# A change to a kernel

A Trainium2 kernel in raw Bass. Each change is traced through the code before it is run; then its result is given, and at the end why.

## The inputs

From the reference program:

~~~python
kernel_name = 'mk_adj_preln_d4_adj_512_728a98'
~~~

The reference program's inputs, by name, type and shape:

~~~text
x: float32 [128, 128, 512]
adj: int32 [128, 128, 128]
L0_gnn_W: float32 [512, 512]
L0_gnn_a1: float32 [512, 1]
L0_gnn_a2: float32 [512, 1]
L1_gnn_W1: float32 [512, 1024]
L1_gnn_att_src1: float32 [4, 256]
L1_gnn_att_dst1: float32 [4, 256]
L1_gnn_b1: float32 [1024]
L1_gnn_W2: float32 [1024, 512]
L1_gnn_att_src2: float32 [1, 512]
L1_gnn_att_dst2: float32 [1, 512]
L1_gnn_b2: float32 [512]
L2_gnn_attn_w_src: float32 [512]
L2_gnn_attn_w_dst: float32 [512]
L2_gnn_attn_b: float32 [1]
L3_gnn_W_proj: float32 [512, 512]
L3_gnn_W_att: float32 [8, 128]
L3_gnn_b_att: float32 [8]
~~~

## The kernel

This version passes the check below. Parts that the changes do not touch are left out, as marked.

~~~python
from contextlib import ExitStack
import concourse.bass as bass
from concourse import mybir
ALU = mybir.AluOpType
ACT = mybir.ActivationFunctionType
AX_X = mybir.AxisListType.X
F32 = mybir.dt.float32
F32R = mybir.dt.float32r
BF16 = mybir.dt.bfloat16
I32 = mybir.dt.int32
P = 128
SKEW = 6
UNROLL = 6
PEELED = SKEW + 2
SLOPE = 0.2
BIG = 5.0e9
EPS = 1e-5
class Graph:
    def __init__(self, turn, skew):
        self.turn, self.skew = turn, skew
        self.offset = turn.step - skew
    @property
    def live(self):
        return self.turn.loop is not None or 0 <= self.offset < self.turn.graphs
    def slot(self, ring):
        return self.offset % ring
    def made(self, back=0):
        return self.turn.value(UNROLL, self.offset + 1 - back)
    def turns_of(self, ring, each, back=0):
        return self.turn.value(UNROLL // ring * each, ((self.offset - back) // ring + 1) * each)
    def index(self):
        return self.turn.value(UNROLL, self.offset)
class Turn:
    def __init__(self, eng, graphs, step, loop=None, kept=None):
        self.eng, self.graphs, self.step, self.loop, self.kept = eng, graphs, step, loop, kept
    def graph(self, skew):
        return Graph(self, skew)
    def value(self, scale, add):
        if self.loop is None:
            return max(0, add)
        if (scale, add) not in self.kept:
            self.kept[scale, add] = self.eng.snap(self.loop * scale + add)
        return self.kept[scale, add]
def run_turns(eng, graphs, turn_body, before=0):
    turns = graphs + SKEW
    loops = (graphs - PEELED) // UNROLL
    for n in range(PEELED):
        turn_body(Turn(eng, graphs, n))
    if loops > 1:
        with eng.Fori(0, loops) as loop:
            kept = {}
            for j in range(UNROLL):
                turn_body(Turn(eng, graphs, PEELED + j, loop, kept))
    else:
        loops = 0
    for n in range(PEELED + loops * UNROLL, turns):
        turn_body(Turn(eng, graphs, n))
def build(nc, x, adj, a0_w, a0_a1, a0_a2, w1, att_src1, att_dst1, b1, w2, att_src2, att_dst2, b2,
          attn_src, attn_dst, attn_b, w_proj, w_att, b_att, ident_in, out):
    G, N, D = x.shape
# ... lines 61 to 65 left out
    C = D // P
# ... lines 67 to 72 left out
    HB = H3 // 2
    KA = K3 + 1
    NMIN = 96
    assert E1 % 6 == 0 and B1 <= 512
    with ExitStack() as ctx:
        def sb(name, shape, dt=F32):
            return ctx.enter_context(nc.sbuf_tensor(name, shape, dt))
        def psum(name, shape):
            return ctx.enter_context(nc.psum_tensor(name, shape, F32))
        sems = {}
        def sem(name):
            if name not in sems:
                sems[name] = ctx.enter_context(nc.semaphore(name))
            return sems[name]
# ... lines 87 to 100 left out
        t_row = {0: sb("t_row0", [P, D]), 2: sb("t_row2", [P, D])}
        attn_b_all = sb("attn_b_all", [P, 1])
        b_att_all = sb("b_att_all", [P, H3])
        XR, MR, X1R, X3R, OR = 3, 6, 3, 2, 2
        x_in = sb("x_in", [P, XR, D])
        adj_in = sb("adj_in", [P, XR, P], I32)
        mask = sb("mask", [P, MR, P], BF16)
        mask_loop = sb("mask_loop", [P, MR, P], BF16)
        x1 = sb("x1", [P, X1R, D])
        x2 = sb("x2", [P, D])
        x3 = sb("x3", [P, X3R, D])
        out_sb = sb("out_sb", [P, OR, D])
        h = [sb(f"h{i}", [P, D]) for i in range(4)]
        bn = [sb(f"bn{i}", [P, 6]) for i in range(4)]
        mv = [sb(f"mv{i}", [P, 2]) for i in range(4)]
        rs = [sb(f"rs{i}", [P, 3]) for i in range(4)]
        st = {i: sb(f"st{i}", [P, 2]) for i in (0, 2)}
        product = sb("product", [P, 2, D])
        one = ("L0", "L1b", "L2")
        nl1 = {k: sb(f"nl_{k}", [P, 2, P]) for k in one}
        nm1 = {k: sb(f"nm_{k}", [P, 1]) for k in one}
        p1 = {k: sb(f"p_{k}", [P, P]) for k in one}
        pT1 = {k: sb(f"pT_{k}", [P, P]) for k in one}
        sum1 = {k: sb(f"sum_{k}", [P, 2]) for k in one}
        hT_hi = {k: sb(f"hT_hi{k}", [P, D], F32R) for k in (1, 3)}
        hT_lo = {k: sb(f"hT_lo{k}", [P, D], F32R) for k in (1, 3)}
        xl = sb("xl", [P, E1])
        nlB = sb("nlB", [P, 2, H1, P])
        nmB = sb("nmB", [P, H1])
        dB = sb("dB", [P, H1, P])
# ... lines 131 to 146 left out
        bank_a = psum("bank_a", [P, 512])
        bank_b = psum("bank_b", [P, 3, 512])
        bank_c = psum("bank_c", [P, 2, 512])
        bank_e = psum("bank_e", [P, 2, 512])
# ... lines 151 to 170 left out
        def _(sp):
            consts_in, w_in = sem("consts_in"), [sem("w_in0"), sem("w_in1")]
            def row(src):
                return src.rearrange("(a n) -> a n", a=1)
            sp.dma_start(ident[:], ident_in).then_inc(consts_in, 16)
            for dst, src in (
                (att1[1][:, 0:D1], row(att_src1.rearrange("h f -> (h f)"))),
                (att1[0][:, 0:D1], row(att_dst1.rearrange("h f -> (h f)"))),
                (att2[1], att_src2), (att2[0], att_dst2),
                (b1_row[:, 0:D1], row(b1)), (b2_row[:, 0:D], row(b2)),
                (s_row[2][:], row(attn_src)), (t_row[2][:], row(attn_dst)),
                (attn_b_all[:], row(attn_b)), (b_att_all[:], row(b_att)),
            ):
                sp.dma_start(dst, src.to_broadcast([P, src.shape[1]])).then_inc(consts_in, 16)
            for i in range(2):
                src = w_att[:, i * K3:(i + 1) * K3].rearrange("(a h) k -> a h k", a=1)
                sp.dma_start(att3[i].rearrange("p (h k) -> p h k", h=H3),
                             src.to_broadcast([P, H3, K3])).then_inc(consts_in, 16)
            sp.dma_start(st3[:, 0, 0:C], a0_a1.rearrange("(p c) a -> p (c a)", p=P)).then_inc(consts_in, 16)
            sp.dma_start(st3[:, 1, 0:C], a0_a2.rearrange("(p c) a -> p (c a)", p=P)).then_inc(consts_in, 16)
            for c in range(C):
                dst = (x3[:, c, :] if c < 2 else out_sb[:, c - 2, :])
                sp.dma_start(dst, a0_w.rearrange("(p c) f -> c p f", p=P)[c]).then_inc(consts_in, 16)
            for n, (kind, c) in enumerate(w_chunks):
                if n >= 2:
                    sp.wait_ge(sem("w_split"), n - 1)
                sp.dma_start(stage[n % 2][:, 0:w_cols[kind]], w_dram[kind][c]).then_inc(w_in[n % 2], 16)
            sp.wait_ge(sem("w_split"), len(w_chunks))
            def load(g):
                s = g.slot(XR)
                sp.wait_ge(sem("x1_made"), g.made(XR))
                sp.wait_ge(sem("mask_made"), g.made(XR))
                sp.dma_start(x_in[:, s, :], x[g.index()]).then_inc(sem(f"x_loaded{s}"), 16)
                sp.dma_start(adj_in[:, s, :], adj[g.index()]).then_inc(sem(f"x_loaded{s}"), 16)
            def store(g):
                s = g.slot(OR)
                sp.wait_ge(sem("out_made"), g.made())
                sp.dma_start(out[g.index()], out_sb[:, s, :]).then_inc(sem(f"out_stored{s}"), 16)
            def turn(t):
                if t.graph(0).live:
                    load(t.graph(0))
                if t.graph(6).live:
                    store(t.graph(6))
            run_turns(sp, G, turn)
            for s in range(OR):
                sp.wait_ge(sem(f"out_stored{s}"), 16 * len(range(s, G, OR)))
        @block.tensor
        def _(pe):
            mm = nc.tensor.matmul
            pe.wait_ge(sem("consts_in"), 16 * CONSTS)
            for i in range(2):
                for c in range(C):
                    w = x3[:, c, :] if c < 2 else out_sb[:, c - 2, :]
                    last = mm(bank_e[:, i, :], st3[:, i, c:c + 1].to_broadcast([P, P]), w,
                              start=(c == 0), stop=(c == C - 1))
            last.then_inc(sem("u0_made"), 1)
            pe.wait_ge(sem("setup_done"), 3)
            def masks_and_t(bank, mask_l, mask_r, t_cols):
# ... lines 229 to 234 left out
            def direct(m, heads):
                if heads == 1:
                    return identb[:], m
                return identb[:], m.rearrange("p (a n) -> p a n", a=1).to_broadcast([P, heads, P])
            def turned(m, heads):
                if heads == 1:
                    return m, identb[:]
                return m, identb[:].rearrange("p (a n) -> p a n", a=1).to_broadcast([P, heads, P])
            def to_columns(bank, src):
                for c in range(C):
                    last = nc.tensor.transpose(bank[:, c * P:(c + 1) * P], src[:, c * P:(c + 1) * P], ident[:])
                return last
# ... lines 247 to 253 left out
            def turn(t):
                A, B, Cg, Dg, E, Z = [t.graph(k) for k in (1, 2, 3, 4, 5, 6)]
                def turn_exp_L3():
                    if Z.live:
                        for i in range(2):
                            pe.wait_ge(sem(f"L3_exp{i}"), Z.made())
                            for k in range(HB):
                                head = i * HB + k
                                last = nc.tensor.transpose(bank_e[:, i, k * P:(k + 1) * P], pE[:, head, :], ident[:])
                            last.then_inc(sem(f"L3_turned{i}"), 1)
                def scores_L0():
                    if A.live:
# ... lines 266 to 270 left out
                        m_l, m_r = direct(mask[:, A.slot(MR), :], 1)
                        masks_and_t([bank_a][0], m_l, m_r, [st[0][:, 1:2]]).then_inc(sem("L0_scores"), 1)
                def product_L3():
                    if Z.live:
                        for i in range(2):
                            pe.wait_ge(sem(f"L3_pT{i}"), Z.made())
                            for k in range(HB):
                                head = i * HB + k
                                last = mm(bank_e[:, i, k * KA:k * KA + NMIN], pTE[:, head, :],
                                          xa[:, head * KA:head * KA + NMIN], start=True, stop=True)
                        last.then_inc(sem("L3_out"), 1)
                def turn_h1():
                    if B.live:
                        pe.wait_ge(sem("h_made1"), B.made())
                        pe.wait_ge(sem("L1a_pT"), B.made(1))
                        to_columns(bank_b[:, 2, :], h[1][:]).then_inc(sem("L1a_hT"), 1)
                def turn_exp_L0():
                    if A.live:
                        pe.wait_ge(sem("L0_exp"), A.made())
                        nc.tensor.transpose(bank_a[:, 0:P], p1["L0"][:], ident[:]).then_inc(sem("L0_turned"), 1)
                def project_L1b_first():
                    if Cg.live:
                        if t.loop is None and t.step == 3:
                            pe.wait_ge(sem("w_split"), C + C1)
                        pe.wait_ge(sem("g_lo_first"), Cg.made())
                        pe.wait_ge(sem("x2_made"), Cg.made(1))
                        project([bank_c[:, 0, :], bank_c[:, 1, :]], B2, range(C1 // 2), C1,
                                lambda c: g_hi[:, c, :], lambda c: g_lo[:, c, :], w2_hi, w2_lo)
                def project_L1a():
                    if B.live:
                        if t.loop is None and t.step == 2:
                            pe.wait_ge(sem("w_split"), C)
                        pe.wait_ge(sem("L1a_hT_lo"), B.made())
                        pe.wait_ge(sem("g_made_last"), B.made(1))
                        project([bank_b[:, b, :] for b in range(3)], B1, range(C), C,
                                lambda c: hT_hi[1][:, c * P:(c + 1) * P], lambda c: hT_lo[1][:, c * P:(c + 1) * P],
                                w1_hi, w1_lo).then_inc(sem("L1a_xl"), 1)
                def product_L0():
                    if A.live:
                        pe.wait_ge(sem("L0_pT"), A.made())
                        mm(bank_a[:], pT1["L0"][:], h[0][:], start=True, stop=True).then_inc(sem("L0_out"), 1)
                def turn_h3():
                    if E.live:
                        pe.wait_ge(sem("h_made3"), E.made())
                        pe.wait_ge(sem("out_read"), E.made(1))
                        to_columns(bank_e[:, 0, :], h[3][:]).then_inc(sem("L3_hT"), 1)
                def scores_L1a():
                    if B.live:
                        pe.wait_ge(sem("xl_made"), B.made())
                        m_l, m_r = turned(mask_loop[:, B.slot(MR), :], H1)
                        masks_and_t(bank_b[:, 2, :], m_l, m_r,
                                    [xl[:, D1 + H1 + k:D1 + H1 + k + 1] for k in range(H1)]).then_inc(sem("L1a_scores"), 1)
                def scores_L2():
                    if Dg.live:
                        pe.wait_ge(sem("st_made2"), Dg.made())
                        if A.live:
                            pe.wait_ge(sem("x1_made"), A.made())
                        else:
                            pe.wait_ge(sem("x3_made"), Dg.made(1))
                        m_l, m_r = direct(mask_loop[:, Dg.slot(MR), :], 1)
                        masks_and_t(bank_a, m_l, m_r, [st[2][:, 1:2]]).then_inc(sem("L2_scores"), 1)
                def project_L1b_last():
                    if Cg.live:
                        pe.wait_ge(sem("g_lo_last"), Cg.made())
                        project([bank_c[:, 0, :], bank_c[:, 1, :]], B2, range(C1 // 2, C1), C1,
                                lambda c: g_hi[:, c, :], lambda c: g_lo[:, c, :], w2_hi, w2_lo).then_inc(sem("L1b_xl"), 1)
                def project_L3():
                    if E.live:
                        if t.loop is None and t.step == 5:
                            pe.wait_ge(sem("w_split"), len(w_chunks))
                        pe.wait_ge(sem("L3_hT_lo"), E.made())
                        project([bank_e[:, 0, :], bank_e[:, 1, :]], B3, range(C), C,
                                lambda c: hT_hi[3][:, c * P:(c + 1) * P], lambda c: hT_lo[3][:, c * P:(c + 1) * P],
                                w3_hi, w3_lo).then_inc(sem("L3_xl"), 1)
                def turn_exp_L2():
                    if Dg.live:
                        pe.wait_ge(sem("L2_exp"), Dg.made())
                        nc.tensor.transpose(bank_a[:, 0:P], p1["L2"][:], ident[:]).then_inc(sem("L2_turned"), 1)
                def scores_L1b():
                    if Cg.live:
                        pe.wait_ge(sem("xl2_made"), Cg.made())
                        m_l, m_r = turned(mask_loop[:, Cg.slot(MR), :], 1)
                        masks_and_t(bank_c[:, 0, :], m_l, m_r, [xl2[:, D + 1:D + 2]]).then_inc(sem("L1b_scores"), 1)
                def product_L2():
                    if Dg.live:
                        pe.wait_ge(sem("L2_pT"), Dg.made())
                        mm(bank_a[:], pT1["L2"][:], h[2][:], start=True, stop=True).then_inc(sem("L2_out"), 1)
                def scores3(i):
                    if E.live:
                        pe.wait_ge(sem("xa_made"), E.made())
                        m_l, m_r = direct(mask[:, E.slot(MR), :], HB)
                        masks_and_t(bank_e[:, i, :], m_l, m_r,
                                    [st3[:, 1, i * HB + k:i * HB + k + 1] for k in range(HB)])\
                            .then_inc(sem(f"L3_scores{i}"), 1)
                def turn_prob_L1a():
                    if B.live:
                        pe.wait_ge(sem("L1a_prob"), B.made())
                        for k in range(H1):
                            last = nc.tensor.transpose(bank_b[:, 2, k * P:(k + 1) * P], pB[:, k, :], ident[:])
                        last.then_inc(sem("L1a_turned"), 1)
                def turn_exp_L1b():
                    if Cg.live:
                        pe.wait_ge(sem("L1b_exp"), Cg.made())
                        nc.tensor.transpose(bank_c[:, 0, 0:P], p1["L1b"][:], ident[:]).then_inc(sem("L1b_turned"), 1)
                def product_L1a():
                    if B.live:
                        pe.wait_ge(sem("L1a_pT"), B.made())
                        for c in range(C1):
                            bank, at = c // (C1 // 2), c % (C1 // 2)
                            last = mm(bank_b[:, bank, at * P:(at + 1) * P], xl[:, c * P:(c + 1) * P],
                                      pTB[:, c * P // F1, :], start=(at == 0), stop=(at == C1 // 2 - 1))
                            if at == C1 // 2 - 1:
                                last.then_inc(sem(f"L1a_out{bank}"), 1)
                def product_L1b():
                    if Cg.live:
                        pe.wait_ge(sem("L1b_pT"), Cg.made())
                        mm(bank_c[:, 1, :], pT1["L1b"][:], xl2[:, 0:D], start=True, stop=True)\
                            .then_inc(sem("L1b_out"), 1)
                scores_L0()
                turn_h1()
                project_L1b_first()
                turn_exp_L0()
                turn_exp_L3()
                project_L1a()
                product_L3()
                product_L0()
                turn_h3()
                scores_L1a()
                project_L1b_last()
                scores_L2()
                project_L3()
                scores_L1b()
                turn_exp_L2()
                scores3(0)
                turn_prob_L1a()
                turn_exp_L1b()
                scores3(1)
                product_L1a()
                product_L2()
                product_L1b()
            run_turns(pe, G, turn)
        @block.scalar
        def _(act):
            activation = nc.scalar.activation
            for n, (kind, c) in enumerate(w_chunks):
                hi, lo, cols, (s_at, t_at), heads, att = w_parts(kind)
                act.wait_ge(sem("w_in0" if n % 2 == 0 else "w_in1"), 16 * (n // 2 + 1))
                for to, frm, count in cols:
                    activation(hi[:, c, to:to + count], stage[n % 2][:, frm:frm + count], ACT.Copy)\
                        .then_inc(sem("w_hi"), 1)
                act.wait_ge(sem("ext_made"), n + 1)
                activation(hi[:, c, s_at:s_at + heads], ext[:, n % 2, 0:heads], ACT.Copy).then_inc(sem("w_hi"), 1)
                activation(hi[:, c, t_at:t_at + heads], ext[:, n % 2, 8:8 + heads], ACT.Copy).then_inc(sem("w_hi"), 1)
                if kind == "w2":
                    activation(hi[:, c, D + 2:E2], ext[:, n % 2, 8:10], ACT.Copy, scale=0.0).then_inc(sem("w_hi"), 1)
            def norm(layer, g, free):
                src = {0: x_in[:, g.slot(XR), :], 1: x1[:, g.slot(X1R), :], 2: x2[:], 3: x3[:, g.slot(X3R), :]}[layer]
                act.wait_ge(sem(f"rs_made{layer}"), g.made())
                act.wait_ge(sem(free[0]), g.made(free[1]))
                activation(h[layer][:], src, ACT.Relu, bias=rs[layer][:, 2:3], scale=rs[layer][:, 1:2])\
                    .then_inc(sem(f"h_made{layer}"), 1)
            def exp_one(key, g):
                act.wait_ge(sem(f"{key}_min"), g.made())
                act.wait_ge(sem(f"{key}_turned"), g.made(1))
                act.wait_ge(sem(f"{key}_recip"), g.made(1))
                activation(p1[key][:], nl1[key][:, 1, :], ACT.Exp, bias=nm1[key][:], scale=-1.0,
                           accum_out=sum1[key][:, 0:1]).then_inc(sem(f"{key}_exp"), 1)
            def pT_one(key, g, bank):
                act.wait_ge(sem(f"{key}_turned"), g.made())
                act.wait_ge(sem(f"{key}_out"), g.made(1))
                activation(pT1[key][:], bank, ACT.Copy).then_inc(sem(f"{key}_pT"), 1)
            def turn(t):
                N0, A, B, Cg, Dg, E, Z = [t.graph(k) for k in range(7)]
                def pT_L3():
                    if Z.live:
                        for i in range(2):
                            act.wait_ge(sem(f"L3_turned{i}"), Z.made())
                            act.wait_ge(sem("L3_out"), Z.made(1))
                            activation(pTE[:, i * HB:(i + 1) * HB, :],
                                       bank_e[:, i, :].rearrange("p (k n) -> p k n", k=HB), ACT.Copy)\
                                .then_inc(sem(f"L3_pT{i}"), 1)
                def norm2():
                    if Dg.live:
                        norm(2, Dg, ("L2_out", 1))
                def exp_L0():
                    if A.live:
                        exp_one("L0", A)
                def hT_hi_L1a():
                    if B.live:
                        act.wait_ge(sem("L1a_hT"), B.made())
                        act.wait_ge(sem("L1a_xl"), B.made(1))
                        activation(hT_hi[1][:], bank_b[:, 2, :], ACT.Copy).then_inc(sem("L1a_hT_hi"), 1)
                def pT_L0():
                    if A.live:
                        pT_one("L0", A, bank_a[:, 0:P])
                def hT_hi_L3():
                    if E.live:
                        act.wait_ge(sem("L3_hT"), E.made())
                        act.wait_ge(sem("L3_xl"), E.made(1))
                        activation(hT_hi[3][:], bank_e[:, 0, :], ACT.Copy).then_inc(sem("L3_hT_hi"), 1)
                def norm0():
                    if N0.live:
                        norm(0, N0, ("L0_out", 1))
                def norm1():
                    if A.live:
                        norm(1, A, ("L1a_hT", 1))
                def exp_L2():
                    if Dg.live:
                        exp_one("L2", Dg)
                def pT_L2():
                    if Dg.live:
                        pT_one("L2", Dg, bank_a[:, 0:P])
                def exp_L1a():
                    if B.live:
                        act.wait_ge(sem("L1a_shifted"), B.made())
                        act.wait_ge(sem("L1a_prob"), B.made(1))
                        activation(dB[:], dB[:], ACT.Exp, scale=-1.0).then_inc(sem("L1a_exp"), 1)
                def values_L3():
                    if E.live:
                        act.wait_ge(sem("st3_made"), E.made())
                        act.wait_ge(sem("L3_out"), E.made(1))
                        src = bank_e[:, :, 0:D // 2].rearrange("p b (k n) -> p b k n", k=HB)
                        activation(xa_heads[:, :, 0:K3].rearrange("p (b k) n -> p b k n", b=2), src, ACT.Copy)\
                            .then_inc(sem("xa_made"), 1)
                def exp_L1b():
                    if Cg.live:
                        exp_one("L1b", Cg)
# ... lines 498 to 503 left out
                def pT_L1b():
                    if Cg.live:
                        pT_one("L1b", Cg, bank_c[:, 0, 0:P])
                def norm3():
                    if Dg.live:
                        norm(3, Dg, ("L3_hT", 1))
                def elu_exp(i):
                    if B.live:
                        act.wait_ge(sem(f"L1a_out{i}"), B.made())
                        act.wait_ge(sem(("g_made_first", "g_made_last")[i]), B.made(1))
                        half = slice(i * (C1 // 2), (i + 1) * (C1 // 2))
                        activation(elu[:, half, :], bank_b[:, i, :].rearrange("p (c n) -> p c n", c=C1 // 2),
                                   ACT.Exp).then_inc(sem(f"elu_exp{i}"), 1)
                def g_high(i):
                    if B.live:
                        act.wait_ge(sem(("g_made_first", "g_made_last")[i]), B.made())
                        act.wait_ge(sem("L1b_xl"), B.made(1))
                        half = slice(i * (C1 // 2), (i + 1) * (C1 // 2))
                        activation(g_hi[:, half, :], g1[:, half, :], ACT.Copy).then_inc(sem(f"g_hi{i}"), 1)
                def exp3(i):
                    if E.live:
                        act.wait_ge(sem(f"L3_shifted{i}"), E.made())
                        act.wait_ge(sem(f"L3_turned{i}"), E.made(1))
                        activation(pE[:, i * HB:(i + 1) * HB, :], nlE[:, i * HB:(i + 1) * HB, :], ACT.Exp,
                                   scale=-1.0).then_inc(sem(f"L3_exp{i}"), 1)
                hT_hi_L1a()
                exp_L0()
                norm2()
                pT_L0()
                pT_L3()
                norm0()
                hT_hi_L3()
                norm1()
                exp_L1a()
                exp_L2()
                values_L3()
                pT_L2()
                exp_L1b()
                pT_L1a()
                pT_L1b()
                elu_exp(0)
                elu_exp(1)
                g_high(0)
                g_high(1)
                exp3(0)
                exp3(1)
                norm3()
            run_turns(act, G, turn)
        @block.vector
        def _(dve):
            tt, ts, stt = nc.vector.tensor_tensor, nc.vector.tensor_scalar, nc.vector.scalar_tensor_tensor
            dve.wait_ge(sem("consts_in"), 16 * CONSTS)
            ts(nident[:], ident[:], -1.0, None, ALU.mult).then_inc(sem("setup_done"), 1)
            nc.vector.tensor_copy(identb[:], ident[:]).then_inc(sem("setup_done"), 1)
            ts(offdiag[:], ident[:], -1.0, 1.0, ALU.mult, ALU.add).then_inc(sem("setup_vec"), 1)
            nc.vector.memset(nhalf[:], -0.5).then_inc(sem("setup_vec"), 1)
            ts(att1[0][:, 0:D1], att1[0][:, 0:D1], -1.0, None, ALU.mult).then_inc(sem("setup_vec"), 1)
            ts(att2[0], att2[0], -1.0, None, ALU.mult).then_inc(sem("setup_vec"), 1)
            ts(att3[0], att3[0], -1.0, None, ALU.mult).then_inc(sem("setup_vec"), 1)
            ts(s_row[2][:], s_row[2][:], -1.0, None, ALU.mult).then_inc(sem("setup_vec"), 1)
            nc.vector.memset(b1_row[:, D1:E1], 0.0).then_inc(sem("setup_vec"), 1)
            nc.vector.memset(b2_row[:, D:E2], 0.0).then_inc(sem("setup_vec"), 1)
            nc.vector.memset(xa[:], 1.0).then_inc(sem("setup_done"), 1)
            dve.wait_ge(sem("u0_made"), 1)
            ts(s_row[0][:], bank_e[:, 0, :], -1.0, None, ALU.mult).then_inc(sem("setup_vec"), 1)
            nc.vector.tensor_copy(t_row[0][:], bank_e[:, 1, :]).then_inc(sem("setup_vec"), 1)
            dve.wait_ge(sem("setup_vec"), 10)
            his = 0
            for n, (kind, c) in enumerate(w_chunks):
                hi, lo, cols, (s_at, t_at), heads, att = w_parts(kind)
                width = w_cols[kind]
                dve.wait_ge(sem("w_in0" if n % 2 == 0 else "w_in1"), 16 * (n // 2 + 1))
                dve.wait_ge(sem("w_split"), n)
                for i in range(2):
# ... lines 578 to 582 left out
                    last = nc.vector.tensor_reduce(
                        ext[:, n % 2, 8 * i:8 * i + heads],
                        multiplied[:, 0:width].rearrange("p (h k) -> p h k", h=heads), AX_X, ALU.add)
                    last.then_inc(sem("ext_sums"), 1)
                dve.wait_ge(sem("ext_sums"), 2 * n + 2)
                nc.vector.tensor_copy(ext[:, n % 2, 8 + heads:10], ext[:, n % 2, 0:2 - heads])\
                    .then_inc(sem("ext_made"), 1) if heads < 2 else \
                    nc.vector.memset(nm1["L0"][:], 0.0).then_inc(sem("ext_made"), 1)
                his += len(cols) + 2 + (kind == "w2")
                dve.wait_ge(sem("w_hi"), his)
# ... lines 593 to 597 left out
                for k, (to, whole, count) in enumerate(parts):
                    last = tt(lo[:, c, to:to + count], whole, hi[:, c, to:to + count].bitcast(F32), ALU.subtract)
                last.then_inc(sem("w_split"), 1)
            dve.wait_ge(sem("w_split"), len(w_chunks))
            def stats(layer, g, src):
                nc.vector.bn_stats(bn[layer][:], src).then_inc(sem(f"bn_made{layer}"), 1)
                dve.wait_ge(sem(f"bn_made{layer}"), g.made())
                dve.wait_ge(sem(f"rs_made{layer}"), g.made(1))
                dve.sem_inc(sem("passed_dve"), 1)
                nc.vector.bn_aggr(mv[layer][:], bn[layer][:]).then_inc(sem(f"mv_made{layer}"), 1)
            def score_columns(layer, g, scores):
                dve.wait_ge(sem(f"h_made{layer}"), g.made())
                dve.wait_ge(sem(scores), g.made(1))
                for i, (row, sign) in enumerate(((s_row, 1.0), (t_row, 1.0))):
                    last = nc.vector.tensor_tensor_reduce(product[:, i, :], h[layer][:], row[layer][:], sign, 0.0,
                                                          ALU.mult, ALU.add, st[layer][:, i:i + 1])
                last.then_inc(sem(f"st_made{layer}"), 1)
            def softmax_one(key, g, bank, ns, bias=None):
                dve.wait_ge(sem(f"{key}_scores"), g.made())
                dve.wait_ge(sem(f"{key}_exp"), g.made(1))
                if bias is None:
                    ts(nl1[key][:, 0, :], bank, ns, None, ALU.add).then_inc(sem(f"{key}_v"), 1)
                else:
                    ts(nl1[key][:, 0, :], bank, ns, bias, ALU.add, ALU.subtract).then_inc(sem(f"{key}_v"), 1)
                dve.wait_ge(sem(f"{key}_v"), g.made())
                stt(nl1[key][:, 1, :], nl1[key][:, 0, :], SLOPE, nl1[key][:, 0, :], ALU.mult, ALU.min)\
                    .then_inc(sem(f"{key}_nl"), 1)
                dve.wait_ge(sem(f"{key}_nl"), g.made())
                nc.vector.tensor_reduce(nm1[key][:], nl1[key][:, 1, :], AX_X, ALU.min).then_inc(sem(f"{key}_min"), 1)
            def recip_one(key, g):
                dve.wait_ge(sem(f"{key}_exp"), g.made())
                nc.vector.reciprocal(sum1[key][:, 1:2], sum1[key][:, 0:1]).then_inc(sem(f"{key}_recip"), 1)
            def residual(key, g, bank, src, dst, made):
                dve.wait_ge(sem(f"{key}_out"), g.made())
                dve.wait_ge(sem(f"{key}_recip"), g.made())
                stt(dst, bank, sum1[key][:, 1:2], src, ALU.mult, ALU.add).then_inc(sem(made), 1)
            def turn(t):
                N0, A, B, Cg, Dg, E, Z = [t.graph(k) for k in range(7)]
                def stats_2():
                    if Cg.live:
                        dve.wait_ge(sem("x2_made"), Cg.made())
                        stats(2, Cg, x2[:])
                def min_L0():
                    if A.live:
                        softmax_one("L0", A, bank_a[:, 0:P], st[0][:, 0:1])
                def result_L3():
                    if Z.live:
                        dve.wait_ge(sem("L3_out"), Z.made())
                        wide = bank_e[:, :, 0:HB * KA].rearrange("p b (k n) -> p b k n", k=HB)
                        nc.vector.reciprocal(rcE[:], wide[:, :, :, K3]).then_inc(sem("L3_recip"), 1)
                        dve.wait_ge(sem("L3_recip"), Z.made())
                        dve.wait_ge(sem("out_made"), Z.made(1))
                        r4 = rE[:].rearrange("p (b k n) -> p b k n", b=2, k=HB)
                        rc4 = rcE[:].rearrange("p b (k a) -> p b k a", a=1).to_broadcast([P, 2, HB, K3])
                        tt(r4, wide[:, :, :, 0:K3], rc4, ALU.mult).then_inc(sem("out_read"), 1)
                def out_L3():
                    if Z.live:
                        dve.wait_ge(sem("out_read"), Z.made())
                        dve.wait_ge(sem(f"out_stored{Z.slot(OR)}"), Z.turns_of(OR, 16, OR))
                        stt(out_sb[:, Z.slot(OR), :], rE[:], 0.0, x3[:, Z.slot(X3R), :], ALU.max, ALU.add)\
                            .then_inc(sem("out_made"), 1)
                def columns_L2():
                    if Dg.live:
                        score_columns(2, Dg, "L2_scores")
                def hT_lo_L1a():
                    if B.live:
                        dve.wait_ge(sem("L1a_hT_hi"), B.made())
                        dve.wait_ge(sem("L1a_xl"), B.made(1))
                        tt(hT_lo[1][:], bank_b[:, 2, :], hT_hi[1][:].bitcast(F32), ALU.subtract)\
                            .then_inc(sem("L1a_hT_lo"), 1)
                def recip_L0():
                    if A.live:
                        recip_one("L0", A)
                def stats_0():
                    if N0.live:
                        dve.wait_ge(sem(f"x_loaded{N0.slot(XR)}"), N0.turns_of(XR, 32))
                        stats(0, N0, x_in[:, N0.slot(XR), :])
                def columns_L0():
                    if N0.live:
                        score_columns(0, N0, "L0_scores")
                def values_L1a():
                    if B.live:
                        dve.wait_ge(sem("L1a_xl"), B.made())
                        dve.wait_ge(sem("L1a_out1"), B.made(1))
                        tt(xl[:].rearrange("p (b n) -> p b n", b=3), bank_b[:, :, 0:B1],
                           b1_row[:].rearrange("p (b n) -> p b n", b=3), ALU.add).then_inc(sem("xl_made"), 1)
                def residual_L0():
                    if A.live:
                        dve.wait_ge(sem("h_made1"), A.made(3))
                        residual("L0", A, bank_a[:], x_in[:, A.slot(XR), :], x1[:, A.slot(X1R), :], "x1_made")
                def stats_1():
                    if A.live:
                        dve.wait_ge(sem("x1_made"), A.made())
                        stats(1, A, x1[:, A.slot(X1R), :])
                def hT_lo_L3():
                    if E.live:
                        dve.wait_ge(sem("L3_hT_hi"), E.made())
                        dve.wait_ge(sem("L3_xl"), E.made(1))
                        tt(hT_lo[3][:], bank_e[:, 0, :], hT_hi[3][:].bitcast(F32), ALU.subtract)\
                            .then_inc(sem("L3_hT_lo"), 1)
                def min_L1a():
                    if B.live:
                        dve.wait_ge(sem("L1a_scores"), B.made())
                        dve.wait_ge(sem("L1a_shifted"), B.made(1))
                        ns = xl[:, D1:D1 + H1].rearrange("p (h a) -> p h a", a=1).to_broadcast([P, H1, P])
                        tt(nlB[:, 0], bank_b[:, 2, :].rearrange("p (h n) -> p h n", h=H1), ns, ALU.add)\
                            .then_inc(sem("L1a_v"), 1)
                        dve.wait_ge(sem("L1a_v"), B.made())
                        stt(nlB[:, 1], nlB[:, 0], SLOPE, nlB[:, 0], ALU.mult, ALU.min).then_inc(sem("L1a_nl"), 1)
                        dve.wait_ge(sem("L1a_nl"), B.made())
                        nc.vector.tensor_reduce(nmB[:], nlB[:, 1], AX_X, ALU.min).then_inc(sem("L1a_min"), 1)
                def min_L2():
                    if Dg.live:
                        softmax_one("L2", Dg, bank_a[:, 0:P], st[2][:, 0:1], attn_b_all[:])
                def sum_L1a():
                    if B.live:
                        dve.wait_ge(sem("L1a_exp"), B.made())
                        dve.wait_ge(sem("L1a_prob"), B.made(1))
                        nc.vector.tensor_reduce(sumB[:, 0, :], dB[:], AX_X, ALU.add).then_inc(sem("L1a_sum"), 1)
                        dve.wait_ge(sem("L1a_sum"), B.made())
                        nc.vector.reciprocal(sumB[:, 1, :], sumB[:, 0, :]).then_inc(sem("L1a_recip"), 1)
                def recip_L2():
                    if Dg.live:
                        recip_one("L2", Dg)
                def values_L1b():
                    if Cg.live:
                        dve.wait_ge(sem("L1b_xl"), Cg.made())
                        dve.wait_ge(sem("L1b_out"), Cg.made(1))
                        tt(xl2[:].rearrange("p (b n) -> p b n", b=2), bank_c[:, :, 0:B2],
                           b2_row[:].rearrange("p (b n) -> p b n", b=2), ALU.add).then_inc(sem("xl2_made"), 1)
                def columns_L3():
                    if E.live:
                        dve.wait_ge(sem("L3_xl"), E.made())
                        dve.wait_ge(sem("L3_scores1"), E.made(1))
                        tt(st3[:, 0, :], bank_e[:, 0, D // 2:B3], b_att_all[:], ALU.subtract).then_inc(sem("st3_s"), 1)
                        nc.vector.tensor_copy(st3[:, 1, :], bank_e[:, 1, D // 2:B3]).then_inc(sem("st3_made"), 1)
                def residual_L2():
                    if Dg.live:
                        dve.wait_ge(sem("out_made"), Dg.made(2))
                        residual("L2", Dg, bank_a[:], x2[:], x3[:, Dg.slot(X3R), :], "x3_made")
                def stats_3():
                    if Dg.live:
                        dve.wait_ge(sem("x3_made"), Dg.made())
                        stats(3, Dg, x3[:, Dg.slot(X3R), :])
                def min_L1b():
                    if Cg.live:
                        softmax_one("L1b", Cg, bank_c[:, 0, 0:P], xl2[:, D:D + 1])
                def v_L3(i):
                    if E.live:
                        dve.wait_ge(sem(f"L3_scores{i}"), E.made())
                        dve.wait_ge(sem("L3_exp1"), E.made(1))
                        dve.wait_ge(sem("st3_s"), E.made())
                        half = slice(i * HB, (i + 1) * HB)
                        ns = st3[:, 0, half].rearrange("p (h a) -> p h a", a=1).to_broadcast([P, HB, P])
                        tt(nlE[:, half, :], bank_e[:, i, :].rearrange("p (h n) -> p h n", h=HB), ns, ALU.add)\
                            .then_inc(sem(f"L3_v{i}"), 1)
                def recip_L1b():
                    if Cg.live:
                        recip_one("L1b", Cg)
                def nl_L3():
                    if E.live:
                        dve.wait_ge(sem("L3_v1"), E.made())
                        stt(nlE[:], nlE[:], SLOPE, nlE[:], ALU.mult, ALU.min).then_inc(sem("L3_nl"), 1)
                def min_L3():
                    if E.live:
                        dve.wait_ge(sem("L3_nl"), E.made())
                        nc.vector.tensor_reduce(nmE[:], nlE[:], AX_X, ALU.min).then_inc(sem("L3_min"), 1)
                def elu_L1a(i, name):
                    if B.live:
                        half = slice(i * (C1 // 2), (i + 1) * (C1 // 2))
                        dve.wait_ge(sem(f"elu_exp{i}"), B.made())
                        ts(elu[:, half, :], elu[:, half, :], 1.0, -1.0, ALU.min, ALU.add)\
                            .then_inc(sem(f"elu_clamped{i}"), 1)
                        dve.wait_ge(sem(f"elu_clamped{i}"), B.made())
                        dve.wait_ge(sem("g_lo_last"), B.made(1))
                        tt(g1[:, half, :], bank_b[:, i, :].rearrange("p (c n) -> p c n", c=C1 // 2),
                           elu[:, half, :], ALU.max).then_inc(sem(name), 1)
                def g_lo_first():
                    if B.live:
                        dve.wait_ge(sem("g_hi0"), B.made())
                        half = slice(0, C1 // 2)
                        tt(g_lo[:, half, :], g1[:, half, :], g_hi[:, half, :].bitcast(F32), ALU.subtract)\
                            .then_inc(sem("g_lo_first"), 1)
                def residual_L1b():
                    if Cg.live:
                        dve.wait_ge(sem("h_made2"), Cg.made(1))
                        residual("L1b", Cg, bank_c[:, 1, :], x1[:, Cg.slot(X1R), :], x2[:], "x2_made")
                hT_lo_L1a()
                min_L0()
                columns_L2()
                stats_0()
                recip_L0()
                columns_L0()
                values_L1a()
                result_L3()
                residual_L0()
                out_L3()
                stats_1()
                hT_lo_L3()
                min_L1a()
                min_L2()
                sum_L1a()
                values_L1b()
                columns_L3()
                recip_L2()
                v_L3(0)
                min_L1b()
                v_L3(1)
                recip_L1b()
                nl_L3()
                elu_L1a(0, "g_made_first")
                min_L3()
                elu_L1a(1, "g_made_last")
                g_lo_first()
                residual_L2()
                stats_3()
                residual_L1b()
                stats_2()
            run_turns(dve, G, turn)
        @block.gpsimd
        def _(pool):
            tt, ts = nc.gpsimd.tensor_tensor, nc.gpsimd.tensor_scalar
            pool.wait_ge(sem("setup_vec"), 10)
            pool.wait_ge(sem("w_split"), len(w_chunks))
            def scale_and_bias(layer, g):
                pool.wait_ge(sem(f"mv_made{layer}"), g.made())
                pool.wait_ge(sem(f"h_made{layer}"), g.made(1))
                pool.sem_inc(sem("passed_pool"), 1)
                v, r, b = [rs[layer][:, k:k + 1] for k in range(3)]
                ts(v, mv[layer][:, 1:2], EPS, None, ALU.add).then_inc(sem(f"var_made{layer}"), 1)
                pool.wait_ge(sem(f"var_made{layer}"), g.made())
                tt(r, v, nhalf[:], ALU.pow).then_inc(sem(f"rstd_made{layer}"), 1)
                pool.wait_ge(sem(f"rstd_made{layer}"), g.made())
                pool.sem_inc(sem("passed_pool"), 1)
                ts(b, mv[layer][:, 0:1], r, -1.0, ALU.mult, ALU.mult).then_inc(sem(f"rs_made{layer}"), 1)
            def turn(t):
                N0, A, B, Cg, Dg, E, Z = [t.graph(k) for k in range(7)]
                def norm_2():
                    if Dg.live:
                        scale_and_bias(2, Dg)
                def norm_0_masks():
                    if N0.live:
                        scale_and_bias(0, N0)
                        s, m = N0.slot(XR), N0.slot(MR)
                        pool.wait_ge(sem(f"x_loaded{s}"), N0.turns_of(XR, 32))
                        pool.wait_ge(sem("L3_scores1"), N0.made(MR))
                        pool.sem_inc(sem("passed_pool"), 1)
                        ts(mask[:, m, :], adj_in[:, s, :], -BIG, BIG, ALU.mult, ALU.add).then_inc(sem("mask_made"), 1)
                        pool.wait_ge(sem("mask_made"), N0.made())
                        tt(mask_loop[:, m, :], mask[:, m, :], offdiag[:], ALU.mult).then_inc(sem("masks_made"), 1)
                def norm_1():
                    if A.live:
                        scale_and_bias(1, A)
                def shift_L1a():
                    if B.live:
                        pool.wait_ge(sem("L1a_min"), B.made())
                        pool.wait_ge(sem("L1a_prob"), B.made(1))
                        nm = nmB[:].rearrange("p (h a) -> p h a", a=1).to_broadcast([P, H1, P])
                        tt(dB[:], nlB[:, 1], nm, ALU.subtract).then_inc(sem("L1a_shifted"), 1)
                        pool.wait_ge(sem("L1a_recip"), B.made())
                        pool.wait_ge(sem("L1a_turned"), B.made(1))
                        rc = sumB[:, 1, :].rearrange("p (h a) -> p h a", a=1).to_broadcast([P, H1, P])
                        tt(pB[:], dB[:], rc, ALU.mult).then_inc(sem("L1a_prob"), 1)
                def norm_3():
                    if Dg.live:
                        scale_and_bias(3, Dg)
                def shift_L3():
                    if E.live:
                        for i in range(2):
                            half = slice(i * HB, (i + 1) * HB)
                            pool.wait_ge(sem("L3_min"), E.made())
                            nm = nmE[:, half].rearrange("p (h a) -> p h a", a=1).to_broadcast([P, HB, P])
                            tt(nlE[:, half, :], nlE[:, half, :], nm, ALU.subtract).then_inc(sem(f"L3_shifted{i}"), 1)
                def g_lo_last():
                    if B.live:
                        pool.wait_ge(sem("g_hi1"), B.made())
                        pool.wait_ge(sem("L1b_xl"), B.made(1))
                        half = slice(C1 // 2, C1)
                        tt(g_lo[:, half, :], g1[:, half, :], g_hi[:, half, :].bitcast(F32), ALU.subtract)\
                            .then_inc(sem("g_lo_last"), 1)
                norm_2()
                norm_0_masks()
                norm_1()
                shift_L1a()
                shift_L3()
                g_lo_last()
                norm_3()
            run_turns(pool, G, turn)
CONSTS = 19
_INS = ["x", "adj", "L0_gnn_W", "L0_gnn_a1", "L0_gnn_a2", "L1_gnn_W1", "L1_gnn_att_src1", "L1_gnn_att_dst1",
        "L1_gnn_b1", "L1_gnn_W2", "L1_gnn_att_src2", "L1_gnn_att_dst2", "L1_gnn_b2", "L2_gnn_attn_w_src",
        "L2_gnn_attn_w_dst", "L2_gnn_attn_b", "L3_gnn_W_proj", "L3_gnn_W_att", "L3_gnn_b_att"]
def kernel(**inputs):
    import concourse.bacc as bacc
    import numpy as np
    from concourse.bass_utils import run_bass_kernel_spmd
    nc = bacc.Bacc("TRN2", target_bir_lowering=False, num_devices=1)
    ins = {f"in_{name}": np.ascontiguousarray(inputs[name]) for name in _INS}
    ins["in_ident"] = np.eye(P, dtype=np.float32)
    aps = [nc.dram_tensor(n, a.shape, mybir.dt.from_np(a.dtype), kind="ExternalInput").ap() for n, a in ins.items()]
    out = nc.dram_tensor("out", inputs["x"].shape, F32, kind="ExternalOutput").ap()
# ... lines 899 to 902 left out
~~~

## The check

Each version is built for the chip and then run in the instruction-level simulator with its race detector on. The run must end, and the outputs must be finite and agree with the reference within bounds. A version can fail by a data race, a semaphore race, a deadlock, NaN or inf, wrong values, a read of memory that it has not written, or a refusal by the build. The simulator fills memory that was never written with NaN and refuses most reads of bytes that still belong to an earlier tile.

## Change 1, to the kernel above

~~~diff
--- before.py
+++ after.py
@@ -110,12 +110,12 @@
         x2 = sb("x2", [P, D])
         x3 = sb("x3", [P, X3R, D])
         out_sb = sb("out_sb", [P, OR, D])
-        h = [sb(f"h{i}", [P, D]) for i in range(4)]
+        h = [sb(f"h{i}", [P, 2 if i == 0 else 1, D]) for i in range(4)]
         bn = [sb(f"bn{i}", [P, 6]) for i in range(4)]
         mv = [sb(f"mv{i}", [P, 2]) for i in range(4)]
         rs = [sb(f"rs{i}", [P, 3]) for i in range(4)]
         st = {i: sb(f"st{i}", [P, 2]) for i in (0, 2)}
-        product = sb("product", [P, 2, D])
+        product = sb("product", [P, 4, D], BF16)
         one = ("L0", "L1b", "L2")
         nl1 = {k: sb(f"nl_{k}", [P, 2, P]) for k in one}
         nm1 = {k: sb(f"nm_{k}", [P, 1]) for k in one}
@@ -283,7 +283,7 @@
                     if B.live:
                         pe.wait_ge(sem("h_made1"), B.made())
                         pe.wait_ge(sem("L1a_pT"), B.made(1))
-                        to_columns(bank_b[:, 2, :], h[1][:]).then_inc(sem("L1a_hT"), 1)
+                        to_columns(bank_b[:, 2, :], h[1][:, 0, :]).then_inc(sem("L1a_hT"), 1)
                 def turn_exp_L0():
                     if A.live:
                         pe.wait_ge(sem("L0_exp"), A.made())
@@ -308,12 +308,12 @@
                 def product_L0():
                     if A.live:
                         pe.wait_ge(sem("L0_pT"), A.made())
-                        mm(bank_a[:], pT1["L0"][:], h[0][:], start=True, stop=True).then_inc(sem("L0_out"), 1)
+                        mm(bank_a[:], pT1["L0"][:], h[0][:, A.slot(2), :], start=True, stop=True).then_inc(sem("L0_out"), 1)
                 def turn_h3():
                     if E.live:
                         pe.wait_ge(sem("h_made3"), E.made())
                         pe.wait_ge(sem("out_read"), E.made(1))
-                        to_columns(bank_e[:, 0, :], h[3][:]).then_inc(sem("L3_hT"), 1)
+                        to_columns(bank_e[:, 0, :], h[3][:, 0, :]).then_inc(sem("L3_hT"), 1)
                 def scores_L1a():
                     if B.live:
                         pe.wait_ge(sem("xl_made"), B.made())
@@ -354,7 +354,7 @@
                 def product_L2():
                     if Dg.live:
                         pe.wait_ge(sem("L2_pT"), Dg.made())
-                        mm(bank_a[:], pT1["L2"][:], h[2][:], start=True, stop=True).then_inc(sem("L2_out"), 1)
+                        mm(bank_a[:], pT1["L2"][:], h[2][:, 0, :], start=True, stop=True).then_inc(sem("L2_out"), 1)
                 def scores3(i):
                     if E.live:
                         pe.wait_ge(sem("xa_made"), E.made())
@@ -390,12 +390,12 @@
                 turn_h1()
                 project_L1b_first()
                 turn_exp_L0()
+                project_L1a()
                 turn_exp_L3()
-                project_L1a()
+                product_L0()
                 product_L3()
-                product_L0()
+                scores_L1a()
                 turn_h3()
-                scores_L1a()
                 project_L1b_last()
                 scores_L2()
                 project_L3()
@@ -403,10 +403,10 @@
                 turn_exp_L2()
                 scores3(0)
                 turn_prob_L1a()
+                product_L2()
                 turn_exp_L1b()
+                product_L1a()
                 scores3(1)
-                product_L1a()
-                product_L2()
                 product_L1b()
             run_turns(pe, G, turn)
         @block.scalar
@@ -427,7 +427,7 @@
                 src = {0: x_in[:, g.slot(XR), :], 1: x1[:, g.slot(X1R), :], 2: x2[:], 3: x3[:, g.slot(X3R), :]}[layer]
                 act.wait_ge(sem(f"rs_made{layer}"), g.made())
                 act.wait_ge(sem(free[0]), g.made(free[1]))
-                activation(h[layer][:], src, ACT.Relu, bias=rs[layer][:, 2:3], scale=rs[layer][:, 1:2])\
+                activation(h[layer][:, g.slot(2) if layer == 0 else 0, :], src, ACT.Relu, bias=rs[layer][:, 2:3], scale=rs[layer][:, 1:2])\
                     .then_inc(sem(f"h_made{layer}"), 1)
             def exp_one(key, g):
                 act.wait_ge(sem(f"{key}_min"), g.made())
@@ -470,7 +470,7 @@
                         activation(hT_hi[3][:], bank_e[:, 0, :], ACT.Copy).then_inc(sem("L3_hT_hi"), 1)
                 def norm0():
                     if N0.live:
-                        norm(0, N0, ("L0_out", 1))
+                        norm(0, N0, ("L0_out", 2))
                 def norm1():
                     if A.live:
                         norm(1, A, ("L1a_hT", 1))
@@ -530,10 +530,10 @@
                 exp_L0()
                 norm2()
                 pT_L0()
+                norm0()
                 pT_L3()
-                norm0()
+                norm1()
                 hT_hi_L3()
-                norm1()
                 exp_L1a()
                 exp_L2()
                 values_L3()
@@ -545,9 +545,9 @@
                 elu_exp(1)
                 g_high(0)
                 g_high(1)
+                norm3()
                 exp3(0)
                 exp3(1)
-                norm3()
             run_turns(act, G, turn)
         @block.vector
         def _(dve):
@@ -609,7 +609,7 @@
                 dve.wait_ge(sem(f"h_made{layer}"), g.made())
                 dve.wait_ge(sem(scores), g.made(1))
                 for i, (row, sign) in enumerate(((s_row, 1.0), (t_row, 1.0))):
-                    last = nc.vector.tensor_tensor_reduce(product[:, i, :], h[layer][:], row[layer][:], sign, 0.0,
+                    last = nc.vector.tensor_tensor_reduce(product[:, layer + i, :], h[layer][:, g.slot(2) if layer == 0 else 0, :], row[layer][:], sign, 0.0,
                                                           ALU.mult, ALU.add, st[layer][:, i:i + 1])
                 last.then_inc(sem(f"st_made{layer}"), 1)
             def softmax_one(key, g, bank, ns, bias=None):
@@ -784,34 +784,34 @@
                         residual("L1b", Cg, bank_c[:, 1, :], x1[:, Cg.slot(X1R), :], x2[:], "x2_made")
                 hT_lo_L1a()
                 min_L0()
-                columns_L2()
                 stats_0()
                 recip_L0()
                 columns_L0()
+                columns_L2()
                 values_L1a()
+                residual_L0()
                 result_L3()
-                residual_L0()
+                stats_1()
                 out_L3()
-                stats_1()
+                min_L1a()
                 hT_lo_L3()
-                min_L1a()
                 min_L2()
                 sum_L1a()
                 values_L1b()
                 columns_L3()
                 recip_L2()
+                min_L1b()
                 v_L3(0)
-                min_L1b()
-                v_L3(1)
+                residual_L2()
+                stats_3()
                 recip_L1b()
-                nl_L3()
                 elu_L1a(0, "g_made_first")
-                min_L3()
                 elu_L1a(1, "g_made_last")
                 g_lo_first()
-                residual_L2()
-                stats_3()
+                v_L3(1)
                 residual_L1b()
+                nl_L3()
+                min_L3()
                 stats_2()
             run_turns(dve, G, turn)
         @block.gpsimd
@@ -879,9 +879,9 @@
                 norm_0_masks()
                 norm_1()
                 shift_L1a()
+                norm_3()
+                g_lo_last()
                 shift_L3()
-                g_lo_last()
-                norm_3()
             run_turns(pool, G, turn)
 CONSTS = 19
 _INS = ["x", "adj", "L0_gnn_W", "L0_gnn_a1", "L0_gnn_a2", "L1_gnn_W1", "L1_gnn_att_src1", "L1_gnn_att_dst1",
~~~

### Trace

1. The diff in order.
 - `h`: `h[0]` becomes [P, 2, D], the others [P, 1, D]; with D = 512 that adds 2 KiB per partition.
 - `product`: [P, 2, D] F32 becomes [P, 4, D] BF16; 4096 bytes both times.
 - PE: `turn_h1`, `turn_h3` and `product_L2` index `[:, 0, :]`; `product_L0` reads `h[0][:, A.slot(2), :]`.
 - PE order: `project_L1a` before `turn_exp_L3`, `product_L0` before `product_L3`, `scores_L1a` before `turn_h3`; `product_L2`, `turn_exp_L1b`, `product_L1a` and then `scores3(1)`.
 - ACT: `norm` writes a slot for layer 0 and `norm0` waits `("L0_out", 2)`. `norm0` precedes `pT_L3`, `norm1` precedes `hT_hi_L3`, `norm3` precedes `exp3`.
 - DVE: `score_columns` uses `product[:, layer + i, :]` and the `h[0]` slot; many calls move, notably `columns_L2`, `residual_L0`, `min_L1b`, `residual_L2`, `stats_3`, `v_L3(1)`, `nl_L3` and `min_L3`.
 - Pool: the tail becomes `norm_3`, `g_lo_last`, `shift_L3`.

2. Do all users of `h[0]` agree on the slot? Graph g is N0 at step g and A at step g+1, and `slot` is `offset % ring`. At step 3, `norm0` writes slot 1 for graph 3; at step 4, A has offset 3, so `product_L0` reads slot 1. In the loop the real graph is 6·loop + offset, and 6 is even: step 8 writes slot 0 and step 9 reads slot 0. The last loop step is 13, N0 offset 13, slot 1; the next trip's step 8 has A offset 7, slot 1. The tail resumes at 8 + 6·loops, also even relative to 8. They agree.

3. Is a slot overwritten while read? `norm0` for graph g waits `L0_out` ≥ g−1, so graphs 0..g−2 have finished `product_L0`. For g = 4 it waits 3, and graph 2, the last owner of slot 0, is done. The other reader is `columns_L0(2)` on DVE, which precedes `min_L0(2)` in the strict FIFO. The chain `L0_min`, `L0_exp`, `L0_turned`, `L0_pT`, `L0_out` follows it. For g = 0 and 1 the value is max(0, −1) or 0. The loosened wait covers the ring exactly.

4. Does the looser wait expose anything else in layer 0? `rs[0]` is rewritten only after Pool's `h_made0` ≥ `g.made(1)`. `x_in` is reloaded only after `x1_made` of graph g−3, which follows `L0_out` of that graph. `st[0]` is rewritten by `columns_L0` after `L0_scores` of the previous graph; `min_L0`, its DVE reader, remains earlier in the turn. These stay ordered.

5. Are the `product` rows in bounds and legal? Only layers 0 and 2 call `score_columns`, giving rows 0,1 and 2,3 of 4. The values written to `product` are never used in the printed code; the result is the accumulator `st[layer][:, i:i + 1]`, still F32. The Trainium skill's VectorE page gives FP32 internal compute, so narrowing the elementwise output need not narrow the sum. Whether the builder objects to a BF16 elementwise output beside an F32 accumulator is not shown by these lines; the destination is SBUF, so the 4-byte PSUM write rule does not apply. A small doubt remains.

6. Can the first half of a middle turn deadlock? PE issues `scores_L0`, then `turn_h1` with `h_made1` from the previous turn. ACT's `hT_hi_L1a` and DVE's `hT_lo_L1a` follow. DVE `min_L0` enables `exp_L0`, hence `turn_exp_L0`. `project_L1a` needs `L1a_hT_lo`, already made, and last turn's `g_made_last`. `turn_exp_L3` needs last turn's `L3_exp0/1`. ACT `norm2` needs Pool `norm_2`, fed by last turn's `stats_2`; then `pT_L0`. `product_L0` can run. `norm0` needs `rs_made0`, from Pool, fed by DVE `stats_0`, which comes before `columns_L0`. `pT_L3` follows and releases `product_L3`. No cycle so far.

7. Does DVE keep up? `columns_L0` waits `h_made0`, free by step 6; `columns_L2` waits `h_made2`, earlier on ACT. `values_L1a` gets `L1a_xl`, `residual_L0` gets `L0_out`, `result_L3` gets `L3_out`, and `stats_1` feeds Pool `norm_1`, then ACT `norm1`. `norm1` waits `L1a_hT` of B, given at the start of the turn. `scores_L1a` needs `xl_made`, before `min_L1a`. `turn_h3` needs `out_read` of Z, given by `result_L3`. `hT_hi_L3` then `hT_lo_L3` release `project_L3`, after `scores_L2` has its `x1_made` and `st_made2`. This half closes.

8. Is there a cycle in the second half? `min_L2` needs `L2_scores`; `sum_L1a` needs `exp_L1a`, which needs Pool's first subtract after `min_L1a`. `values_L1b` needs `project_L1b_last`; `columns_L3` needs `project_L3`. Then `xl2_made` frees `scores_L1b`, `exp_L2` frees `turn_exp_L2`, and `values_L3` frees `scores3(0)`. `min_L1b` precedes `v_L3(0)` and needs only `L1b_scores`, issued before `scores3(0)`. `residual_L2` needs `product_L2`, behind `turn_prob_L1a`; Pool's `L1a_prob` needs only `sum_L1a`. `pT_L2` is already possible. `stats_3` frees Pool `norm_3`.

9. The new end of the turn: `exp_L1b` gives `turn_exp_L1b`; `pT_L1a`, `pT_L1b` and `product_L1a` lead to `elu_exp(0)` and `elu_exp(1)`. DVE `elu_L1a(0)` and `(1)` lead to `g_high(0)` and `(1)`, then `g_lo_first` and Pool `g_lo_last`. PE `scores3(1)` is behind `product_L1a`, so `v_L3(1)` is met, then `residual_L1b` by `product_L1b`, then `nl_L3`, `min_L3`. Pool `shift_L3` follows `norm_3` and `g_lo_last`, neither of which needs `L3_min`. ACT `norm3` needs `rs_made3`, before `shift_L3`. Lines inside `pT_L1a` are left out; its order on ACT does not change. No wait points back.

10. Do moved writes lose an order? `residual_L1b` overwrites `x2`, still after `residual_L2` on DVE and after `h_made2` of Dg through `Cg.made(1)`. `x3` for graph Dg uses Dg−2's slot; `out_made` ≥ `Dg.made(2)` is met by this turn's `out_L3`. For step 10, Dg is 6, wait value 5, and Z is graph 4, the fifth. `nl_L3` waits `L3_v1`, and `v_L3(0)` is earlier on the in-order DVE. `norm3` rewrites `h[3]` after `L3_hT` of E.

11. PSUM banks: could `scores3(1)` meet an `elu` read? They use `bank_e[:, 1]` and `bank_b`, different banks. `v_L3(0)` reads `bank_e` half 0 while `scores3(1)` writes half 1. `scores3` waits `xa_made`, which follows both `values_L3` and `st3_made`, so projection reads have ended. `product_L2` writes `bank_a` after `L2_pT`, and `residual_L2` waits `L2_out`. `turn_exp_L3` starts after `L3_exp`, which follows the `v_L3` reads. The free-bank wait in `scores_L0` is left out, and its bank is now evacuated earlier in the preceding turn.

12. Weighing: no fault was found. The riskiest access is `norm0` writing the other half of `h[0]`, closed by `norm(0, N0, ("L0_out", 2))` with the two-slot ring. The residual doubts are the BF16 scratch output and an extra 2 KiB of SBUF whose total cannot be formed. The forecast is a pass.

Verdict before the run: it passes the check (chance of passing: 85 in 100).

### Result

The version passed the check.

## Why change 1 passed

A near version failed with a data race:

~~~text
RaceCondition: Single-core race (core 0)
WRITE(product) without proper synchronization with prior op WRITE(product) which is DVE instruction #238, but this WRITE is only synchronized with DVE instructions through #236.
Prior Instruction I-4813 : DVE TENSOR_TENSOR_REDUCE wait:S[L0_scores]>=4 out=[dt.float32@product_set:[[1024, 128], [1, 512]], dt.float32@st0_set:[[2, 128], [1, 1]]] in=[dt.float32@h0_set:[[1024, 128], [1, 512]], dt.float32@s_row0_set:[[512, 128], [1, 512]], 0, 1] isa_opcode=174 verify=True op_name=TENSOR_TENSOR_REDUCE rd1_en=True subdim=0 shape=CustomDveShape.TTSS imm2=0.0 row=1 perf_max=0 stateful=False 
[cut]
~~~

From that version to this one:

~~~diff
--- before.py
+++ after.py
@@ -116,5 +116,5 @@
         rs = [sb(f"rs{i}", [P, 3]) for i in range(4)]
         st = {i: sb(f"st{i}", [P, 2]) for i in (0, 2)}
-        product = sb("product", [P, 2, D])
+        product = sb("product", [P, 4, D], BF16)
         one = ("L0", "L1b", "L2")
         nl1 = {k: sb(f"nl_{k}", [P, 2, P]) for k in one}
@@ -610,5 +610,5 @@
                 dve.wait_ge(sem(scores), g.made(1))
                 for i, (row, sign) in enumerate(((s_row, 1.0), (t_row, 1.0))):
-                    last = nc.vector.tensor_tensor_reduce(product[:, i, :], h[layer][:, g.slot(2) if layer == 0 else 0, :], row[layer][:], sign, 0.0,
+                    last = nc.vector.tensor_tensor_reduce(product[:, layer + i, :], h[layer][:, g.slot(2) if layer == 0 else 0, :], row[layer][:], sign, 0.0,
                                                           ALU.mult, ALU.add, st[layer][:, i:i + 1])
                 last.then_inc(sem(f"st_made{layer}"), 1)
~~~

The easiest place to break was the scratch buffer `product`. The change puts `columns_L2()` directly after `columns_L0()`, and both call `score_columns`, whose two `tensor_tensor_reduce` calls write `product`.

The near version kept `product[:, i, :]`, so both layers wrote rows 0 and 1. Its message names the earlier write: the layer 0 instruction with `st0_set` and `s_row0_set`, DVE #238. The later write was synchronized only through #236. That later write is likely the layer 2 call; its text is cut.

The deciding rule comes from the message: two DVE writes to the same bytes need a met wait covering the earlier one, or an explicit drain between them, and place in the queue does not count. The later call waits only on `h_made2` and an older `L2_scores`.

Here `product[:, layer + i, :]` gives layer 0 rows 0 and 1, layer 2 rows 2 and 3. BF16 holds the size at 4096 bytes per partition. Rewrites by the same layer come a turn later, after self-waits such as `L1a_v`.

The kernel before the change shared the rows safely: `stats_0()` stood between the calls, and its wait on `bn_made0` covered `columns_L2`.

On a chip. No chip run of this version is shown, and a pass in the simulator leaves that open.

The trace in hindsight. The forecast was right, but step 5 checked `product` only for bounds and dtype. It noted rows "0,1 and 2,3" and never asked what orders the two layers' writes once `columns_L2` follows `columns_L0`. Step 12 named `norm0` as riskiest; steps 2 and 3 close that soundly.

Step 8 is false twice. `min_L1b` "needs only `L1b_scores`": `softmax_one` also waits `L1b_exp` at `g.made(1)`, besides its own `L1b_v` and `L1b_nl`. "`L1a_prob` needs only `sum_L1a`": it also waits `L1a_turned` at `B.made(1)`. Both extra cross-engine waits are on the previous graph, so no cycle follows.

The pass settles the BF16 output and the SBUF space. Steps 9 and 11 touched left-out lines and said so.

To carry over. When a reordering brings two calls on one engine next to each other, check every scratch buffer both write, even one never read, for a met wait or an explicit drain between the writes or for disjoint rows.
